# A change to a kernel

A Trainium2 kernel in raw Bass. Each change is traced through the code before it is run; then its result is given, and at the end why.

## The inputs

From the reference program:

~~~python
kernel_name = 'mk_decoder_postln_d2_seqx_r4_4b9cbd'
~~~

The reference program's inputs, by name, type and shape:

~~~text
x: float32 [8, 256, 256]
ctx_768: float32 [8, 77, 192]
L0_attn_Wq: float32 [256, 256]
L0_attn_Wk: float32 [256, 256]
L0_attn_Wv: float32 [256, 512]
L0_attn_Wg: float32 [256, 512]
L0_attn_gk_w1: float32 [256, 16]
L0_attn_gk_w2: float32 [16, 256]
L0_attn_gk_b2: float32 [256]
L0_attn_g_norm_w: float32 [128]
L0_attn_Wo: float32 [512, 256]
L0_xattn_Wq: float32 [256, 256]
L0_xattn_bq: float32 [256]
L0_xattn_Wkv: float32 [512, 192]
L0_xattn_bkv: float32 [512]
L0_xattn_Wo: float32 [256, 256]
L0_xattn_bo: float32 [256]
L0_ffn_Wg: float32 [256, 8]
L0_ffn_W1: float32 [8, 256, 512]
L0_ffn_W2: float32 [8, 256, 512]
L0_ffn_W3: float32 [8, 512, 256]
L1_attn_Wq: float32 [256, 256]
L1_attn_bq: float32 [256]
L1_attn_Wk: float32 [256, 256]
L1_attn_bk: float32 [256]
L1_attn_Wv: float32 [256, 256]
L1_attn_bv: float32 [256]
L1_attn_Wo: float32 [256, 256]
L1_attn_bo: float32 [256]
L1_xattn_Wq: float32 [256, 256]
L1_xattn_bq: float32 [256]
L1_xattn_Wk: float32 [192, 256]
L1_xattn_bk: float32 [256]
L1_xattn_Wv: float32 [192, 256]
L1_xattn_bv: float32 [256]
L1_xattn_Wo: float32 [256, 256]
L1_xattn_bo: float32 [256]
L1_ffn_gate_w: float32 [8, 256]
L1_ffn_w1: float32 [8, 256, 256]
L1_ffn_b1: float32 [8, 256]
L1_ffn_w2: float32 [8, 256, 256]
L1_ffn_b2: float32 [8, 256]
~~~

## The kernel

This version passes the check below. Parts that the changes do not touch are left out, as marked.

~~~python
from contextlib import ExitStack
import numpy as np
import concourse.bass as bass
from concourse import mybir
F32 = mybir.dt.float32
F32R = mybir.dt.float32r
I32 = mybir.dt.int32
BF16 = mybir.dt.bfloat16
ALU = mybir.AluOpType
ACT = mybir.ActivationFunctionType
AX = mybir.AxisListType
P = 128
B, L, D = 8, 256, 256
NT = L // P
KC = D // P
TILES = B * NT
PAIRS = B // 2
M, DC = 77, 192
# ... lines 19 to 24 left out
H, DH = 16, 16
RT = 4
G = H // RT
# ... lines 28 to 30 left out
TILES0 = (2 * TILES * P + E * (P - 1)) // P
CAP = int(1.25 * B * L / E)
ROOM = B * L
PICKS = 2 * B * L
EARLY = TILES - 2 * NT
WBUFS = 3
XBUFS = 4
SURE = -(-(2 * EARLY * P - E * (P - 1)) // P)
TILES1 = E * CAP // P
PAIR1 = 2 * CAP // P
# ... lines 41 to 46 stand in the diff
class Attn:
    def __init__(self, name, before, every, selfattn, clip):
        self.name, self.before, self.every, self.selfattn, self.clip = name, before, every, selfattn, clip
        self.keys = P if selfattn else M
        self.key_tiles = NT if selfattn else 1
        self.nk = self.keys * self.key_tiles
        self.score_units = G if selfattn else NT
        self.exp_units = G if selfattn else KC
    def at(self, n):
        return self.before + self.every * n
    def scores_at(self, n):
        if self is X0:
            return NT * n
        return NT * PAIRS + (G + NT) * n + (0 if self.selfattn else G)
    def exps_at(self, n):
        if self is X0:
            return KC * n
        return KC * PAIRS + (G + KC) * n + (0 if self.selfattn else G)
X0 = Attn("x0", 0, 1, False, False)
S1 = Attn("s1", PAIRS, 2, True, False)
X1 = Attn("x1", PAIRS + 1, 2, False, True)
# ... lines 68 to 76 left out
def cross_stages(c, clip):
    out = [("k", c), ("kz", c), ("v", c), ("va", c), ("turn", c), ("xinT", c), ("q", c), ("qe", c), ("xb", c)]
    for t in range(NT):
        out += [("scores", c, t), ("max", c, t)]
    out += [("split", c), ("nmT", c), ("nmTe", c)]
    for k in range(KC):
        out.append(("ST", c, k))
        if clip:
            out += [("clip", c, k), ("shift", c, k), ("exp", c, k)]
        else:
            out.append(("exp", c, k))
    return out + after_probs(c)
# ... lines 89 to 100 left out
def self_head(c):
    return [(n, c) for n in ("turn", "xinT", "k", "kz", "q", "qe", "v", "va")]
def lockstep(n, stages):
    return [(s, p, n) for s in stages for p in range(2)]
def with_extra(n, stages, extra):
    out = []
    for s in stages:
        out += lockstep(n, [s]) + [(e, 0, n) for e in extra.get(s[0], [])]
    return out
def first_layer():
    out = lockstep(0, [("g_keys",), ("g_low",), ("g_decay",), ("g_z",)])
    for n in range(PAIRS):
        last = n + 1 == PAIRS
        out += with_extra(n, [(s,) for s in ("g_sp", "g_wv", "g_vs", "g_sums", "g_dec", "g_wg", "g_th", "g_scal", "g_gate", "g_gw",
                                             "g_sc", "g_mask", "g_mix", "g_sq", "g_y", "g_rms", "g_nd")],
                          {"g_sp": [("choose",)], "g_mix": [("count",)], "g_y": [("counts",), ("rank",)]} if last else
                          {"g_dec": [("clear",)]} if n == 1 else {})
# ... lines 118 to 125 stand in the diff
        if n + 1 < PAIRS:
            out += lockstep(n + 1, [("g_decay",), ("g_z",)])
        out += lockstep(n, [("o_route",), ("o_logits",), ("store",)])
    return out
def second_layer(n):
# ... lines 131 to 151 stand in the diff
def play(order, stages):
    for (name, *of), p, n in order:
        if name in stages:
            stages[name](p, n, *of)
def build_program(nc, dram, out, early0, sent0, sent1, outs0, outs1):
    with ExitStack() as ctx:
        def sb(name, shape, dt=F32):
            return ctx.enter_context(nc.sbuf_tensor("sb_" + name, shape, dt))
        sems = {}
        def S(name):
            if name not in sems:
                sems[name] = ctx.enter_context(nc.semaphore(name))
            return sems[name]
# ... lines 165 to 167 left out
        headrow = sb("headrow", [P, G, P], BF16)
        identb = sb("identb", [P, P], BF16)
        winmask = sb("winmask", [P, 2, P], BF16)
        tiebreak = sb("tiebreak", [P, TILES, E])
# ... lines 172 to 176 left out
        reset_early = sb("reset_early", [P, E * EARLY])
        reset_late = sb("reset_late", [P, E * (TILES - EARLY)])
        tile_start = sb("tile_start", [P, TILES])
        tile_no = sb("tile_no", [P, TILES0])
        base = sb("base", [P, 2, E])
        limit = sb("limit", [P, E])
# ... lines 183 to 193 stand in the diff
        wts = sb("wts", [P, 2, TILES])
        hot = sb("hot", [P, 2, TILES, E])
        rt = sb("rt", [P, TILES, E])
        masked = sb("masked", [P, TILES, E])
        rank = sb("rank", [P, E * TILES])
        part = sb("part", [P, E * TILES])
        top = sb("top", [P, 8, TILES])
# ... lines 201 to 204 left out
        counts = sb("counts", [P, 2 * E * EARLY])
        keep = sb("keep", [P, 2, TILES])
        slot = sb("slot", [P, 2, TILES])
        place_at = sb("place_at", [P, 2, 2, TILES])
        slot_i = sb("slot_i", [P, 2, TILES], I32)
        owned = sb("owned", [P, TILES0, E])
        table = sb("table", [P, 2, TILES0])
        table_i = sb("table_i", [P, TILES0], I32)
# ... lines 213 to 218 stand in the diff
        WREG = 8192
        wreg = sb("wreg", [P, WREG])
        def view(t, off, dims, rows=P):
            v = t[0:rows, off:off + int(np.prod(dims))]
            if len(dims) == 2:
                v = v.rearrange("p (a b) -> p a b", a=dims[0])
            if len(dims) == 3:
                v = v.rearrange("p (a b c) -> p a b c", a=dims[0], b=dims[1])
            return v
        def place(t, off, end, items):
            got = {}
            for name, dims in items:
                got[name] = view(t, off, dims)
                off += int(np.prod(dims))
            assert off <= end, (off, end)
            return got
        def attn_items(n):
            return [(f"{n}_{w}", (KC, D)) for w in ("wq", "wk")] + [(f"{n}_{w}", (KC, D)) for w in ("wv", "wo")] + \
# ... lines 237 to 243 left out
        COMMON, REGION = 5120, 10752
        arena = sb("arena", [P, 2 * (COMMON + REGION)])
# ... lines 246 to 266 left out
            b["va"] = sb(f"va{p}", [P, NT, H, 2 * DH])
# ... lines 268 to 271 left out
        for k in range(WBUFS):
            w0t.append(type("Weights", (), place(arena, COMMON + 3072 * k, COMMON + REGION, [
                ("all", (3072,)), ])))
            w0t[k].w1, w0t[k].w2, w0t[k].w3 = (view(arena, COMMON + 3072 * k + o, d) for o, d in
                                               ((0, (KC, FH)), (1024, (KC, FH)), (2048, (MC, D))))
        x0t = [sb(f"x0t{k}", [P, D]) for k in range(XBUFS)]
        y0t = [view(arena, 2 * COMMON + REGION + D * k, (D,)) for k in range(XBUFS)]
        for p in range(2):
            o = 2 * COMMON + REGION + D * XBUFS + 1536 * p
            slots0.append(type("Slots", (), place(arena, o, o + 1536, [("xT", (KC, P)), ("sil", (FH,)), ("hT", (MC, P))])))
        x1t, y1t = view(arena, 0, (TILES1, D)), view(arena, TILES1 * D, (TILES1, D))
        xT1 = view(arena, 2 * TILES1 * D, (KC, TILES1 * P))
        o = 3 * TILES1 * D
        for k in range(XBUFS):
            experts1.append(type("Expert", (), place(arena, o, o + 1282, [("w1", (KC, D)), ("w2", (KC, D)), ("b1", (KC,)), ("b2", (D,))])))
            o += 1282
        hid1 = [view(arena, o + KC * CAP * k, (KC, CAP)) for k in range(2)]
# ... lines 289 to 300 stand in the diff
        def halves(ap):
            return ap.rearrange("p (a b) -> p a b", a=2)
        def chunks128(ap):
            return ap.rearrange("p (a b) -> p a b", b=P)
        block = ctx.enter_context(nc.Block())
        def load_weight(eng, n, signal):
            src = dram[n]
            dst = W.get(n, always.get(n))
            if n[-2:] in ("bv", "bo") or n == "a_gn":
                src = src.broadcast_to([P, src.shape[1]])
            if n in ("x0_wk", "x0_wv", "x1_wk", "x1_wv"):
                for k in range(KC):
                    eng.dma_start(dst[0:CC, k, :], src[k * CC:(k + 1) * CC, :]).then_inc(S(signal), 16)
            else:
                eng.dma_start(dst, src).then_inc(S(signal), 16)
# ... lines 316 to 320 left out
        order0 = first_layer()
# ... lines 322 to 328 left out
        def tiles_of(e, gathered):
            first = PAIR1 * (e // 2)
# ... lines 331 to 335 left out
        def parts_of(e):
            out, at = [], 0
            while at < CAP:
                row = CAP * e + at
# ... lines 340 to 349 left out
        def _(sp):
# ... lines 351 to 364 left out
            def send(p, n, layer):
                tile = 4 * n + 2 * p
                sp.wait_ge(S("store"), B * layer + 2 * n + p + 1)
                late = layer or n + 1 == PAIRS
                for rows in (sent1,) if layer else (sent0,) if late else (early0, sent0):
                    to = rows[2 * P * tile:2 * P * (tile + NT), :].rearrange("(t k p) d -> p t k d", p=P, k=2)
# ... lines 371 to 373 left out
            for n in range(1, PAIRS):
                for p in range(2):
                    sp.wait_ge(S(f"h_kv{p}"), 2 * X0.at(n))
# ... lines 377 to 380 left out
            def load_weights(j):
                sp.wait_ge(S("table"), 2 if j >= SURE else 1)
# ... lines 383 to 385 left out
            sp.wait_ge(S("h_res0"), X0.at(PAIRS))
            sp.wait_ge(S("placed"), 1)
# ... lines 388 to 398 left out
            def fetch(p, n):
                first = 2 * L * (2 * n + p)
                sp.dma_start(bufs[p].yg, outs0[first:first + 2 * L, :].rearrange("(t k p) d -> p t k d", p=P, k=2)
                             ).then_inc(S(f"fetched{p}"), 16)
            for k in range(XBUFS):
                sp.wait_ge(S(f"t_out{k}"), 16 * len(range(k, TILES0, XBUFS)))
# ... lines 405 to 408 left out
            for n in range(1, PAIRS):
                for p in range(2):
                    sp.wait_ge(S(f"a_res{p}"), PAIRS + n)
                    fetch(p, n)
                for p in range(2):
                    sp.wait_ge(S(f"h_kv{p}"), 2 * (X1.at(n - 1) + 1))
# ... lines 415 to 419 left out
            for p in range(2):
                sp.wait_ge(S(f"logits{p}"), 2 * PAIRS)
# ... lines 422 to 433 left out
            sp.wait_ge(S("e_out"), 16 * TILES1)
# ... lines 435 to 443 left out
        def _(act):
# ... lines 445 to 467 left out
            def exp(p, n, c, u):
                b = bufs[p]
                act.wait_ge(S(f"h_ST{p}"), c.exps_at(n) + u + 1)
                if c.selfattn:
                    src, dst = bank(p, 0, RT).rearrange("p r k -> p (r k)"), b.PT[:, u, :]
                else:
                    src = bank(p, 0, RT)[0:M].rearrange("p r (g q) -> p g r q", g=2)
                    dst = b.PT[0:M, 2 * u:2 * u + 2, 0:RT * L].rearrange("p g (r q) -> p g r q", r=RT)
                nc.scalar.activation(dst, src, ACT.Exp).then_inc(S(f"h_PT{p}"), 1)
# ... lines 477 to 479 left out
            def onT(p, n, c):
                act.wait_ge(S(f"h_onT_done{p}"), c.at(n) + 1)
                nc.scalar.activation(bufs[p].onT, halves(bank(p, 2)), ACT.Copy).then_inc(S(f"h_onT{p}"), 1)
# ... lines 483 to 530 left out
            stages = {"xinT": xinT, "qe": queries, "nmTe": shifts, "exp": exp, "OT": heads, "onT": onT, "o_T": out_T, "o_logits": out_logits,
# ... lines 532 to 538 left out
            def picks(nth, placed):
                act.wait_ge(S("placed"), placed)
                nc.scalar.activation(raw[:, :], ps[:, 0, 0:P], ACT.Copy).then_inc(S("raw"), 1)
# ... lines 542 to 552 left out
            def outputs0(j):
                act.wait_ge(S("t_y"), j + 1)
                if j >= XBUFS:
                    act.wait_ge(S(f"t_out{j % XBUFS}"), 16 * (j // XBUFS))
                nc.scalar.activation(y0t[j % XBUFS], bank(1, 3)[:, 0:D], ACT.Copy).then_inc(S("t_ys"), 1)
# ... lines 558 to 572 left out
            for e in range(E):
                b = experts1[e % XBUFS]
                act.wait_ge(S(f"t_w{e % XBUFS}"), weights_at(e))
                if e > 1:
                    act.wait_ge(S("e_y"), e - 1)
                for m in range(KC):
                    act.wait_ge(S("e_u"), KC * e + m + 1)
                    nc.scalar.activation(hid1[e % 2][:, m, :], ps[:, 2 + m, 0:CAP], ACT.Silu, bias=b.b1[:, m:m + 1]).then_inc(S("e_h"), 1)
# ... lines 581 to 588 left out
        def _(dve):
# ... lines 590 to 600 left out
            def scale_bias(names, signal):
                for k, n in enumerate(names):
                    ins = v.tensor_scalar(W[n], W[n], QSCALE, None, ALU.mult)
                ins.then_inc(S(signal), 1)
# ... lines 605 to 607 left out
            v.tensor_scalar(W["a_gn"], W["a_gn"], 0.5, None, ALU.mult).then_inc(S("rescaled"), 1)
            def layernorm(n, p, k, src):
# ... lines 610 to 612 left out
                v.bn_stats(b.st1, src[:, 1, :]).then_inc(S(f"{n}_moments{p}"), 1)
# ... lines 614 to 618 left out
                v.tensor_scalar(b.var, b.mv[:, :, 1], EPS, None, ALU.add).then_inc(S(f"{n}_moments{p}"), 1)
# ... lines 620 to 626 left out
            def keys(p, n, c):
                b = bufs[p]
                dve.wait_ge(S(f"h_kv{p}"), 2 * c.at(n) + 1)
                kz = keys_of(c, p)
# ... lines 631 to 654 left out
            def split(p, n, c):
# ... lines 656 to 662 left out
                v.tensor_copy(b.nmb[:, :, 0:G], nm).then_inc(S(f"h_nm{p}"), 1)
                dve.wait_ge(S(f"h_nm{p}"), c.at(n) + 1)
                v.tensor_tensor(b.nmb[:, :, G:2 * G], nm, b.nmb[:, :, 0:G], ALU.subtract).then_inc(S(f"h_nmb{p}"), 1)
# ... lines 666 to 669 left out
            def norm(p, n, c):
# ... lines 671 to 675 left out
                v.tensor_tensor(b.on.rearrange("p t (h x) -> p t h x", h=H), o[:, :, :, 0:DH],
                                b.rec.unsqueeze(3).broadcast_to([P, NT, H, DH]), ALU.mult).then_inc(S(f"h_on{p}"), 1)
            def residual(p, n, c):
# ... lines 679 to 681 left out
                v.tensor_tensor(b.res, halves(bank(p, 3)), b.xb, ALU.add).then_inc(S(f"h_res{p}"), 1)
                layernorm("h", p, c.at(n), b.res)
            def final(p, n, c):
                normalise("h", p, c.at(n), bufs[p].res, bufs[p].xB if c.selfattn else bufs[p].xo)
            def gla_gate(p, n):
                b = bufs[p]
                dve.wait_ge(S(f"gla_act{p}"), GLA_ACT.done("th", n))
                v.scalar_tensor_tensor(out=b.gw, in0=b.th, scalar=1.0, in1=bank(p, 2, 2), op0=ALU.add,
                                       op1=ALU.mult).then_inc(S(f"gla_dve{p}"), 1)
# ... lines 691 to 696 left out
            def sums(p, n):
# ... lines 698 to 705 left out
                dve.wait_ge(S(f"gla_dve{p}"), GLA_DVE.done("G", n))
# ... lines 707 to 711 left out
            def scaled(p, n):
# ... lines 713 to 715 left out
                v.scalar_tensor_tensor(out=b.qd, in0=halves(bank(p, 0)), scalar=GDK ** -0.5, in1=b.Eq,
                                       op0=ALU.mult, op1=ALU.mult).then_inc(S(f"gla_dve{p}"), 1)
# ... lines 718 to 722 left out
            def mask(p, n):
                b = bufs[p]
                dve.wait_ge(S(f"gla_pe{p}"), GLA_PE.done("A", n))
                v.tensor_tensor(b.AT.rearrange("p (h a) s -> p h (a s)", h=GH), bank(p, 0, 4)[:, :, 0:3 * P],
                                causal[:, :, :].rearrange("p a s -> p (a s)").unsqueeze(1).broadcast_to([P, GH, 3 * P]),
                                ALU.mult).then_inc(S(f"gla_dve{p}"), 1)
            def gated(p, n):
                b = bufs[p]
                dve.wait_ge(S(f"gla_act{p}"), GLA_ACT.done("sq", n))
                v.tensor_reduce(b.ms, b.sq.rearrange("p t (h d) -> p (t h) d", h=GH), axis=AX.X, op=ALU.add).then_inc(S(f"gla_dve{p}"), 1)
                dve.wait_ge(S(f"gla_dve{p}"), GLA_DVE.done("ms", n))
                v.tensor_scalar(b.ms, b.ms, EPS, None, ALU.add).then_inc(S(f"gla_dve{p}"), 1)
                dve.wait_ge(S(f"gla_pool{p}"), GLA_POOL.done("gatew", n))
                v.tensor_tensor(b.y, bank(p, 0, 2), b.gw, ALU.mult).then_inc(S(f"gla_dve{p}"), 1)
            def gla_residual(p, n):
                b = bufs[p]
                dve.wait_ge(S(f"gla_pe{p}"), GLA_PE.done("wo", n))
                v.tensor_tensor(b.res, halves(bank(p, 3)), b.xtok, ALU.add).then_inc(S(f"a_res{p}"), 1)
# ... lines 741 to 758 left out
            stages = {"kz": keys, "va": values, "max": maxima, "split": split, "clip": clip, "norm": norm, "res": residual, "final": final,
# ... lines 760 to 762 left out
            def link(ins):
                chain[0] += 1
                ins.then_inc(S("router_chain"), 1)
                dve.wait_ge(S("router_chain"), chain[0])
# ... lines 767 to 770 left out
            def choose(first, last):
# ... lines 772 to 774 left out
                src = logits[:, t, :]
                for k in range(2):
# ... lines 777 to 782 left out
                    if k == 0:
                        link(v.scalar_tensor_tensor(out=masked[:, t, :], in0=hot[:, 0, t], scalar=-BIG, in1=logits[:, t, :],
                                                    op0=ALU.mult, op1=ALU.add))
                        src = masked[:, t, :]
                v.tensor_tensor(masked[:, t, :], hot[:, 0, t], hot[:, 1, t], ALU.add).then_inc(S("chosen"), 1)
            def ranks(first, last, nth, before, total):
# ... lines 789 to 809 left out
                v.tensor_tensor(place_at[:, 0, :, t], slot[:, :, t], place_at[:, 1, :, t], ALU.subtract).then_inc(S("ranked"), 1)
                dve.wait_ge(S("ranked"), nth)
# ... lines 812 to 817 left out
            def owners(first, last, cum, nth, skipped):
                n = last - first
                mine, row, own, no = table[:, 0, 0:n], table[:, 1, 0:n], owned[:, 0:n, :], tile_no[:, 0:n]
# ... lines 821 to 824 left out
                v.tensor_scalar(table_i[:, first:last], mine, float(E - 1), None, ALU.min).then_inc(S("table"), 1)
                dve.wait_ge(S("table"), nth)
# ... lines 827 to 829 left out
                if skipped is not None:
                    link(v.tensor_scalar(row, row, skipped, None, ALU.add))
                link(v.tensor_scalar(perm[:, first:last], row, row_no[:, 0:1], None, ALU.is_equal))
            def table_early():
                link(v.scalar_tensor_tensor(out=cnt[:, 0, :], in0=start[:, 1, :], scalar=float(1 - P), in1=base[:, 0, :],
                                            op0=ALU.add, op1=ALU.subtract))
                tiles_full(cnt[:, 0, :])
                link(v.tensor_tensor_scan(cnt[:, 2, :], ones[:, 0:E], cnt[:, 1, :], 0.0, ALU.mult, ALU.add))
                link(v.tensor_scalar(sure[:, 1:E + 1], cnt[:, 2, :], float(SURE), None, ALU.min))
                link(v.tensor_tensor(whole[:, 0:E], sure[:, 1:E + 1], sure[:, 0:E], ALU.subtract))
                link(v.tensor_tensor(cnt[:, 3, :], stride[:, :], whole[:, 0:E], ALU.subtract))
                owners(0, SURE, sure[:, 1:E + 1], 1, None)
            def table_late():
                tokens(0)
                tiles_full(cnt[:, 0, :])
                link(v.tensor_tensor(cnt[:, 1, :], cnt[:, 1, :], whole[:, 0:E], ALU.subtract))
                link(v.tensor_tensor_scan(cnt[:, 2, :], ones[:, 0:E], cnt[:, 1, :], 0.0, ALU.mult, ALU.add))
                link(v.tensor_tensor(cnt[:, 3, :], whole[:, 1:E + 1], whole[:, 0:E], ALU.subtract))
                link(v.tensor_tensor(cnt[:, 3, :], cnt[:, 3, :], cnt[:, 1, :], ALU.subtract))
                link(v.tensor_tensor(cnt[:, 3, :], cnt[:, 3, :], stride[:, :], ALU.add))
# ... lines 850 to 865 stand in the diff
                                ).then_inc(S("top2"), 1)
                dve.wait_ge(S("exp2"), nth)
                if over_all:
                    link(v.tensor_reduce(top[:, 6, :], rt[:, :, :], axis=AX.X, op=ALU.add))
                else:
                    link(v.tensor_scalar(top[:, 6, :], top[:, 5, :], 1.0, None, ALU.add))
                link(v.reciprocal(wts[:, 0, :], top[:, 6, :]))
                link(v.tensor_tensor(wts[:, 1, :], top[:, 5, :], wts[:, 0, :], ALU.mult))
            def drop():
                pt = view(part, 0, (E, TILES))
                link(v.tensor_scalar(cnt[:, 1, :], cnt[:, 0, :], float(CAP), None, ALU.is_le))
                for k in range(2):
                    link(v.tensor_tensor(pt, by_expert(hot[:, k]), over(cnt[:, 1, :], TILES), ALU.mult))
                    link(v.tensor_reduce(keep[:, k, :], pt.rearrange("p e t -> p t e"), axis=AX.X, op=ALU.add))
                link(v.tensor_tensor(wts[:, :, :], wts[:, :, :], keep[:, :, :], ALU.mult))
            def choose_early(p, n, layer):
                for q in range(2):
                    dve.wait_ge(S(f"logits{q}"), (layer + 1) * PAIRS - 1)
                choose(0, EARLY)
            def counts_early(p, n, layer):
                dve.wait_ge(S("counted"), 2 * layer + 1)
                v.tensor_copy(counts[:, :], bank(0, 1 if layer else 3)[:, 0:2 * E * EARLY]).then_inc(S("counts"), 1)
            def rank_early(p, n, layer):
                dve.wait_ge(S("counts"), layer + 1)
                ranks(0, EARLY, 2 * layer + 1, counts[:, 0:E * EARLY], counts[:, E * EARLY:2 * E * EARLY])
            def choose_late(layer):
                for q in range(2):
                    dve.wait_ge(S(f"logits{q}"), (layer + 1) * PAIRS)
                choose(EARLY, TILES)
            def rank_late(layer):
                dve.wait_ge(S("counted"), 2 * layer + 2)
                n = E * (TILES - EARLY)
# ... lines 898 to 904 stand in the diff
                b, p = slots0[j % 2], j % 2
                dve.wait_ge(S("t_X"), j + 1)
                v.tensor_copy(b.xT, bank(0, 3)[:, 0:D].rearrange("p (k t) -> p k t", k=KC)).then_inc(S("t_xT"), 1)
            def hidden0(j):
                b, p = slots0[j % 2], j % 2
# ... lines 910 to 913 left out
                v.tensor_tensor(b.hT.rearrange("p m t -> p (m t)"), bank(p, 2), b.sil, ALU.mult).then_inc(S("t_h"), 1)
            turned0(0)
            for j in range(TILES0):
                if j + 1 < TILES0:
                    turned0(j + 1)
                hidden0(j)
                if j == LATE_CHOOSE:
                    choose_late(0)
# ... lines 922 to 928 stand in the diff
                    index(idx0[:, SURE:TILES0], ps[:, 4, :], TILES0 - SURE, 2)
                if j == LATE_WEIGHTS:
                    weigh(1, False)
            dve.wait_ge(S("c_weights"), c_loads)
            scale_bias(["s1_bq", "x1_bq"], "rescaled")
            play(head1, stages)
            for order in order1:
# ... lines 936 to 942 stand in the diff
            drop()
            def turned1(e):
                dve.wait_ge(S("e_X"), e + 1)
                tiles = tiles_of(e, True)
                v.tensor_copy(xT1[:, :, P * tiles[0]:P * (tiles[-1] + 1)], ps[:, 0:2, 0:P * len(tiles)]).then_inc(S("e_xT"), 1)
            def outputs1(e):
                dve.wait_ge(S("e_y"), e + 1)
                for tile, row, n, _ in parts_of(e):
                    r = slice(row, row + n)
                    ins = v.tensor_tensor(y1t[r, tile, :], y1_at(e, tile, r),
                                          experts1[e % XBUFS].b2[r, :], ALU.add)
# ... lines 954 to 959 left out
            def mix_second(b):
# ... lines 961 to 975 left out
                v.tensor_scalar(ln[:, :, 8], ln[:, :, 7], EPS, None, ALU.add).then_inc(S("vars"), 1)
# ... lines 977 to 987 left out
        def _(pool):
# ... lines 989 to 993 left out
            def rstd(n, p, k):
                b = bufs[p]
                pool.wait_ge(S(f"{n}_moments{p}"), 3 * (k + 1))
                g.tensor_tensor(b.rstd, b.var, neghalf[:, 0:NT], ALU.pow).then_inc(S(f"{n}_rstd{p}"), 1)
            def attn_rstd(p, n, c):
                rstd("h", p, c.at(n))
            def biased(p, n, c):
                b = bufs[p]
                if c is X1:
                    pool.wait_ge(S(f"h_out{p}"), S1.at(n) + 1)
                else:
                    pool.wait_ge(S(f"a_out{p}"), n + 1 + (PAIRS if c is S1 else 0))
                g.tensor_tensor(b.xb, b.xB if c is X1 else b.xA, W[f"{c.name}_bo"].unsqueeze(1).broadcast_to([P, NT, D]),
                                ALU.add).then_inc(S(f"h_xb{p}"), 1)
            def store(p, n, c):
# ... lines 1009 to 1022 stand in the diff
                    pool.wait_ge(S("cleared"), 16 * 3)
                    pool.wait_ge(S("sent_early"), 16 * 4 * (PAIRS - 1))
                if j == SURE:
                    pool.wait_ge(S("indexed"), 2)
                    pool.wait_ge(S("sent0"), 16 * 2 * B)
                if j >= XBUFS:
                    pool.wait_ge(S("t_X"), j - XBUFS + 1)
                g.indirect_dma_start(x0t[j % XBUFS][:, :], None, (sent0 if j >= SURE else early0)[:, :], bass.IndirectOffsetOnAxis(ap=idx0[:, j:j + 1], axis=0)
                                     ).then_inc(S(f"t_in{j % XBUFS}"), 16)
            def gather_first(p, n):
                for j in range(XBUFS):
                    gather0(j)
            def gla_gate(p, n):
# ... lines 1036 to 1038 left out
                g.tensor_tensor(gw, gw, W["a_gn"].unsqueeze(1).broadcast_to([P, NT * GH, GDV]), ALU.mult).then_inc(S(f"gla_pool{p}"), 1)
            def rms(p, n):
                b = bufs[p]
                pool.wait_ge(S(f"gla_dve{p}"), GLA_DVE.done("mse", n))
                g.tensor_tensor(b.rms, b.ms, neghalf[:, :], ALU.pow).then_inc(S(f"gla_pool{p}"), 1)
                pool.wait_ge(S(f"gla_pool{p}"), GLA_POOL.done("rms", n))
                pool.wait_ge(S(f"gla_dve{p}"), GLA_DVE.done("y", n))
                y = b.y[:, 0, :].rearrange("p (h d) -> p h d", h=GH)
# ... lines 1047 to 1053 stand in the diff
                                     ).then_inc(S(f"t_out{j % XBUFS}"), 16)
                if j + XBUFS < TILES0:
                    gather0(j + XBUFS)
# ... lines 1057 to 1063 stand in the diff
                                         ).then_inc(S(f"t_in{e % XBUFS}"), 16)
            pool.wait_ge(S("indexed"), 3)
            pool.wait_ge(S("sent1"), 16 * 2 * B)
            for e in range(XBUFS):
                gather1(e)
            for e in range(E):
# ... lines 1070 to 1073 left out
                if e + XBUFS < E:
                    gather1(e + XBUFS)
# ... lines 1076 to 1080 left out
        def _(pe):
            mm, tr = nc.tensor.matmul, nc.tensor.transpose
            def turn(p, n, c):
                b = bufs[p]
                if c is X1:
                    pe.wait_ge(S(f"h_out{p}"), S1.at(n) + 1)
                else:
                    pe.wait_ge(S(f"a_out{p}"), n + 1 + (PAIRS if c is S1 else 0))
# ... lines 1089 to 1099 left out
            def project_k(p, n, c):
# ... lines 1101 to 1104 left out
                else:
# ... lines 1106 to 1109 left out
                    else:
                        pe.wait_ge(S(f"a_in{p}"), 64 * PAIRS + 32 * (n + 1))
                    ins = feat(bank(p, 0), W[f"{c.name}_wk"], b.ctxT, CC, M)
                ins.then_inc(S(f"h_kv{p}"), 1)
            def project_q(p, n, c):
                pe.wait_ge(S(f"h_xinT{p}"), c.at(n) + 1)
                if c.selfattn:
                    pe.wait_ge(S(f"logits{p}"), PAIRS + n)
                feat(bank(p, 2 if c.selfattn else 3), W[f"{c.name}_wq"], bufs[p].xinT, P, L).then_inc(S(f"h_q{p}"), 1)
            def project_v(p, n, c):
                b = bufs[p]
                if c.selfattn and n:
                    pe.wait_ge(S(f"h_res{p}"), X1.at(n - 1) + 1)
                if c is X1 and n + 1 == PAIRS and p == 0:
                    pe.wait_ge(S("counts"), 2)
# ... lines 1125 to 1133 left out
            def scores(p, n, c, u):
                b, kz = bufs[p], keys_of(c, p)
# ... lines 1136 to 1141 left out
                if c.selfattn:
# ... lines 1143 to 1146 left out
                    for r in range(RT):
                        ins = mm(bank(p, r)[:, P:P + L], identb[:, :], winmask[:, :, :].rearrange("p a k -> p (a k)"), start=False, stop=True,
                                 skip_group_check=True)
# ... lines 1150 to 1167 left out
            def products(p, n, c, u):
                b, kz = bufs[p], keys_of(c, p)
# ... lines 1170 to 1181 left out
                if c.selfattn:
                    shifted(p, c, (u, u), range(RT), False)
                    for r in range(RT):
                        ins = mm(bank(p, r)[:, P:P + L], identb[:, :], winmask[:, :, :].rearrange("p a k -> p (a k)"), start=False, stop=True,
                                 skip_group_check=True)
# ... lines 1187 to 1194 left out
            def values(p, n, c):
                b = bufs[p]
                pe.wait_ge(S(f"h_PT{p}"), c.exps_at(n) + c.exp_units)
                for g in range(G):
                    for kt in range(c.key_tiles):
                        for r in range(RT):
                            first = r * c.key_tiles * L + kt * L
# ... lines 1202 to 1247 left out
            def gla_decay(p, n):
                b = bufs[p]
                pe.wait_ge(S(f"gla_act{p}"), GLA_ACT.done("g1", n))
                if n:
                    pe.wait_ge(S(f"h_res{p}"), X0.at(n))
# ... lines 1253 to 1289 left out
            def gla_turn(p, n):
                b = bufs[p]
                if n + 1 == PAIRS and p == 0:
                    pe.wait_ge(S("counts"), 1)
# ... lines 1294 to 1301 left out
            def gla_out(p, n):
                b = bufs[p]
                pe.wait_ge(S(f"gla_act{p}"), GLA_ACT.done("yT", n))
                for t in range(NT):
                    for k in range(VC):
                        ins = mm(bank(p, 3)[:, t * D:(t + 1) * D], b.yT[:, t, k * P:(k + 1) * P], W["a_wo"][:, k, :],
                                 start=(k == 0), stop=(k == VC - 1))
                ins.then_inc(S(f"gla_pe{p}"), 1)
            stages = {"turn": turn, "k": project_k, "q": project_q, "v": project_v, "scores": scores, "nmT": shift_rows, "ST": products,
                      "shift": shift, "values": values, "untr": untranspose, "tout": turn_out, "wo": project_out,
                      "o_turn": lambda p, n: turn_result(p, n, X0), "o_route": lambda p, n: route(p, n, r0),
                      "g_keys": gla_keys, "g_decay": gla_decay, "g_wv": gla_values, "g_wg": gla_gates, "g_sc": gla_scores,
                      "g_mix": gla_mix, "g_turn": gla_turn, "g_wo": gla_out}
            def count(nth, to, first, last):
                pe.wait_ge(S("chosen"), nth)
                chosen, n = masked[:, first:last, :].rearrange("p t e -> p (t e)"), E * (last - first)
                mm(to[:, 0:n], causal[:, 0, :], chosen, start=True, stop=True)
# ... lines 1319 to 1350 stand in the diff
                pe.wait_ge(S(f"t_in{j % XBUFS}"), 16 * (j // XBUFS + 1))
                if j < 2:
                    pe.wait_ge(S(f"logits{p}"), PAIRS)
                for k in range(KC):
                    ins = tr(bank(0, 3)[:, k * P:(k + 1) * P], x0t[j % XBUFS][:, k * P:(k + 1) * P], ident[:, :])
                ins.then_inc(S("t_X"), 1)
            def hidden0(j, w, to, signal):
                for m in range(MC):
                    for k in range(KC):
                        ins = mm(to[:, m * P:(m + 1) * P], w[:, k, m * P:(m + 1) * P], slots0[j % 2].xT[:, k, :],
                                 start=(k == 0), stop=(k == KC - 1))
                ins.then_inc(S(signal), 1)
# ... lines 1363 to 1371 left out
            for j in range(TILES0):
# ... lines 1373 to 1376 left out
                if j + 1 < TILES0:
# ... lines 1378 to 1383 left out
                if j == LATE_CHOOSE + 1:
                    count(2, bank(1, 0), EARLY, TILES)
                if j == LATE_HOTS + 1:
                    place_late(0)
                if j == LATE_RAW:
                    by_tile(ps[:, 4, :], perm[:, SURE:TILES0], 2)
            outputs0(TILES0 - 1)
            pe.wait_ge(S("c_weights"), c_loads)
            play(head1, stages)
# ... lines 1393 to 1399 stand in the diff
                if e:
                    pe.wait_ge(S("e_xT"), e)
                for k in range(KC):
                    for i, t in enumerate(tiles):
                        ins = tr(ps[:, k, P * i:P * (i + 1)], x1t[:, t, k * P:(k + 1) * P], ident[:, :])
                ins.then_inc(S("e_X"), 1)
            count(4, bank(1, 0), EARLY, TILES)
            place_late(1)
            by_tile(ps[:, 4, :], ident[:, 0:TILES1], 3)
            turn1(0)
            for e in range(E):
                b = experts1[e % XBUFS]
                if e + 1 < E:
                    turn1(e + 1)
                pe.wait_ge(S(f"t_w{e % XBUFS}"), weights_at(e))
# ... lines 1415 to 1430 left out
def kernel(**inputs):
# ... lines 1432 to 1476 left out
    r = np.arange(P)
    upper = (r[None, :] >= r[:, None]).astype(np.float32)
    d["ident"] = np.eye(P, dtype=np.float32)
    d["identb"] = np.eye(P, dtype=bf)
    d["causal"] = np.stack([upper, upper, np.ones((P, P), np.float32)], 1)
    odd = (r // DH % 2).astype(np.float32)
    d["headmask"] = np.stack([1 - odd, odd], 1)
    part = r % (2 * DH)
    d["headrow"] = np.broadcast_to(((part[:, None] % G == np.arange(G)[None]) & (part[:, None] < 2 * G))[:, :, None], (P, G, P)).astype(bf)
    d["winmask"] = np.stack([np.where(r[None, :] > r[:, None], -BIG, 0), np.where(r[None, :] < r[:, None], -BIG, 0)], 1).astype(bf)
    d["tiebreak"] = np.broadcast_to(E - np.arange(E, dtype=np.float32), (P, TILES, E))
    tiles = np.arange(TILES)
    for n, t in (("early", EARLY), ("late", TILES - EARLY)):
        d["reset_" + n] = np.broadcast_to(np.tile(np.arange(t) > 0, E).astype(np.float32), (P, E * t))
    d["tile_start"] = np.broadcast_to((tiles * P).astype(np.float32), (P, TILES))
    d["tile_no"] = np.broadcast_to(np.arange(TILES0, dtype=np.float32), (P, TILES0))
    d["base"] = np.broadcast_to(np.stack([ROOM * np.arange(E, dtype=np.float32), CAP * np.arange(E, dtype=np.float32)]), (P, 2, E))
    d["limit"] = d["base"][:, 1] + np.float32(CAP)
# ... lines 1495 to 1501 stand in the diff
        t = np.ascontiguousarray(t)
        arrays["in_" + n] = t
        dram[n] = nc.dram_tensor("in_" + n, t.shape, mybir.dt.from_np(t.dtype), kind="ExternalInput").ap()
    out = nc.dram_tensor("out_x", (B, NT, P, D), F32, kind="ExternalOutput").ap()
    sent0, sent1, outs0, outs1 = (nc.dram_tensor(n, (PICKS + TILES1 * P, D), F32, kind="Internal").ap() for n in ("sent0", "sent1", "outs0", "outs1"))
    early0 = nc.dram_tensor("early0", (2 * EARLY * P, D), F32, kind="Internal").ap()
# ... lines 1508 to 1510 left out
~~~

## The check

Each version is built for the chip and then run in the instruction-level simulator with its race detector on. The run must end, and the outputs must be finite and agree with the reference within bounds. A version can fail by a data race, a semaphore race, a deadlock, NaN or inf, wrong values, a read of memory that it has not written, or a refusal by the build. The simulator fills memory that was never written with NaN and refuses most reads of bytes that still belong to an earlier tile.

## Change 1, to the kernel above

~~~diff
--- before.py
+++ after.py
@@ -41,6 +41,7 @@
 HOTS = 2 * EARLY
 LATE_CHOOSE, LATE_RANK, LATE_HOTS, LATE_TABLE, LATE_RAW, LATE_INDEX, LATE_WEIGHTS = 0, 2, 3, 5, 7, 7, 8
 FAR = 128 * P
+CODE = (127 + 7) * P
 CLAMP = 10000.0
 EPS = 1e-5
 BIG = 1e30
@@ -118,8 +119,8 @@
         out += [(("k", X0), 0, n)] + lockstep(n, [("g_turn",), ("g_yT",), ("g_wo",)]) + [(("k", X0), 1, n)]
         out += lockstep(n, [("g_res",), ("g_rstd",), ("g_fin",)])
         out += with_extra(n, cross_stages(X0, False)[1:],
-                          {"xb": [("hots",)], "split": [("table",)], "tout": [("place", 0, HOTS // 2)], "wo": [("place", HOTS // 2, HOTS)],
-                           "res": [("raw",), ("turned",)], "final": [("index",), ("gather",)]} if last else {})
+                          {"split": [("hots",), ("table",)], "tout": [("place",)], "onT": [("raw",)], "wo": [("turned",)],
+                           "res": [("index",)], "rstd": [("gather",)]} if last else {})
         if n + 1 < PAIRS:
             out += lockstep(n + 1, [("g_keys",), ("g_low",)])
         out += lockstep(n, [("o_turn",), ("o_T",)])
@@ -131,21 +132,19 @@
     ahead = lockstep(n + 1, [("mix",), ("mix_rstd",), ("mix_fin",)])
     out = []
     last = n + 1 == PAIRS
-    extra = {"tout": [("count",), ("counts",)]} if last else {}
     for s in self_stages(S1, [("between",)]):
         if s == ("between",):
-            out += [(("choose",), 0, n)] if last else ahead
+            out += [(("rank",), 0, n), (("hots",), 0, n)] if last else ahead
         else:
-            out += with_extra(n, [s], extra)
-    out += with_extra(n, cross_stages(X1, True), {"va": [("rank",)], "xb": [("hots",)], "tout": [("place", 0, HOTS // 2)],
-                                                  "wo": [("place", HOTS // 2, HOTS)]} if last else {})
+            out += lockstep(n, [s])
+    out += with_extra(n, cross_stages(X1, True), {"tout": [("place",)]} if last else {})
     if n + 1 < PAIRS:
         out += lockstep(n + 1, self_head(S1)[:2])
         out.append((("k", S1), 0, n + 1))
         out += lockstep(n, [("o_turn",), ("o_T",)])
         out.append((("k", S1), 1, n + 1))
         out += lockstep(n, [("o_route",), ("o_logits",), ("store",)])
-        out += lockstep(n + 1, self_head(S1)[3:])
+        out += with_extra(n + 1, self_head(S1)[3:], {"kz": [("choose",)], "qe": [("count",), ("counts",)]} if n + 2 == PAIRS else {})
     else:
         out += lockstep(n, [("o_turn",), ("o_T",), ("o_route",), ("o_logits",), ("store",)])
     return out
@@ -183,11 +182,12 @@
         stride = sb("stride", [P, E])
         count_up = sb("count_up", [P, 2, P], BF16)
         row_no = sb("row_no", [P, 1])
+        row_up = sb("row_up", [P, 1])
         nobody = sb("nobody", [P, TILES0])
         zeros = sb("zeros", [P, D])
         always = {"ident": ident, "causal": causal, "headmask": headmask, "headrow": headrow, "identb": identb,
                   "winmask": winmask, "tiebreak": tiebreak, "r0": r0, "r1": r1, "reset_early": reset_early, "reset_late": reset_late, "tile_start": tile_start,
-                  "tile_no": tile_no, "base": base, "limit": limit, "stride": stride, "count_up": count_up, "row_no": row_no, "nobody": nobody}
+                  "tile_no": tile_no, "base": base, "limit": limit, "stride": stride, "count_up": count_up, "row_no": row_no, "row_up": row_up, "nobody": nobody}
         always = {n: t[:] for n, t in always.items()}
         xres = sb("xres", [P, TILES, D])
         logits = sb("logits", [P, TILES, E])
@@ -213,6 +213,7 @@
         perm = sb("perm", [P, TILES0])
         raw = sb("raw", [P, P])
         unused = sb("unused", [P, TILES0])
+        code = sb("code", [P, TILES0], I32)
         idx0 = sb("idx0", [P, TILES0], I32)
         idx1 = sb("idx1", [P, TILES1], I32)
         lnrow = sb("lnrow", [P, B, NT, 12])
@@ -289,12 +290,11 @@
         yg_all = view(arena, o + 2 * KC * CAP, (B * NT, 2, D))
         assert o + 2 * KC * CAP + B * NT * 2 * D <= 2 * (COMMON + REGION)
         def hot_places(layer):
-            spare = [(wreg, WREG - 3064, 15), (arena, 0, 5), (arena, COMMON + REGION, 5)] if layer else \
-                    [(arena, p * (COMMON + REGION) + COMMON + 1536 + 2048 * g + 1024, 5) for p in range(2) for g in range(G)]
-            return [view(t, off + 192 * k, (192,)).bitcast(BF16).rearrange("p (a b) -> p a b", a=3) for t, off, n in spare for k in range(n)][:HOTS]
+            spare = [(wreg, WREG - 2048, 16), (arena, 0, 8)] if layer else [(arena, COMMON + 1536 + 2048 * g + 1024, 8) for g in range(G)]
+            return [view(t, off + P * k, (P,)).bitcast(BF16).rearrange("p (a b) -> p a b", a=2) for t, off, n in spare for k in range(n)][:HOTS]
         hots = [hot_places(layer) for layer in range(2)]
-        late_hots = [[view(t, off + 192 * k, (192,)).bitcast(BF16).rearrange("p (a b) -> p a b", a=3) for k in range(2 * (TILES - EARLY))]
-                     for t, off in ((arena, 2 * COMMON + REGION + D * XBUFS + 2 * 1536), (wreg, WREG - 3064))]
+        late_hots = [[view(t, off + P * k, (P,)).bitcast(BF16).rearrange("p (a b) -> p a b", a=2) for k in range(2 * (TILES - EARLY))]
+                     for t, off in ((arena, 2 * COMMON + REGION + D * XBUFS + 2 * 1536), (wreg, WREG - 2048))]
         ps = ctx.enter_context(nc.psum_tensor("ps", [P, 8, 512], F32))
         def bank(p, n, k=1):
             return ps[:, 4 * p + n, :] if k == 1 else ps[:, 4 * p + n:4 * p + n + k, :]
@@ -850,16 +850,18 @@
                 owners(SURE, TILES0, cnt[:, 2, :], 2, whole[:, 0:1])
             def index(to, src, n, nth):
                 dve.wait_ge(S("turned"), nth)
-                link(v.scalar_tensor_tensor(out=unused[:, 0:n], in0=src[:, 0:n], scalar=0.0, in1=nobody[:, 0:n], op0=ALU.is_equal, op1=ALU.mult))
-                v.scalar_tensor_tensor(out=to, in0=src[:, 0:n], scalar=float(-P), in1=unused[:, 0:n], op0=ALU.add, op1=ALU.add
+                link(v.tensor_scalar(code[:, 0:n], src[:, 0:n].bitcast(I32), 16, None, ALU.logical_shift_right))
+                link(v.scalar_tensor_tensor(out=unused[:, 0:n], in0=code[:, 0:n], scalar=0.0, in1=nobody[:, 0:n], op0=ALU.is_equal, op1=ALU.mult))
+                v.scalar_tensor_tensor(out=to, in0=code[:, 0:n], scalar=float(-CODE), in1=unused[:, 0:n], op0=ALU.add, op1=ALU.add
                                        ).then_inc(S("indexed"), 1)
-            def hots_late(layer, signalled):
-                for i, to in enumerate(late_hots[layer]):
-                    k, t = i % 2, EARLY + i // 2
+            def one_hots(tables, first, signal):
+                for i, to in enumerate(tables):
+                    k, t = i % 2, first + i // 2
                     row, col = place_at[:, 0, k, t:t + 1], place_at[:, 1, k, t:t + 1]
-                    v.tensor_scalar(to[:, 0, :], count_up[:, 1, :], row, None, ALU.is_equal)
-                    v.tensor_scalar(to[:, 1, :], count_up[:, 0, :], col, float(P * (2 * t + k + 1)), ALU.is_equal, ALU.mult)
-                    v.tensor_scalar(to[:, 2, :], count_up[:, 0, :], col, row_no[:, 0:1], ALU.is_equal, ALU.mult).then_inc(S("hot_late"), 1)
+                    v.tensor_scalar(to[:, 0, :], count_up[:, 1, :], row, row_up[:, 0:1], ALU.is_equal, ALU.mult)
+                    v.tensor_scalar(to[:, 1, :], count_up[:, 0, :], col, float(2 ** (2 * t + k)), ALU.is_equal, ALU.mult).then_inc(S(signal), 1)
+            def hots_late(layer):
+                one_hots(late_hots[layer], EARLY, "hot_late")
             def weigh(nth, over_all):
                 v.tensor_tensor(top[:, 4, :], top[:, 2, :], top[:, 0, :], ALU.subtract)
                 v.tensor_tensor(rt[:, :, :], logits[:, :, :], top[:, 0, :].unsqueeze(2).broadcast_to([P, TILES, E]), ALU.subtract
@@ -898,7 +900,7 @@
                 ranks(EARLY, TILES, 2 * layer + 2, ps[:, 4, 0:n], ps[:, 4, n:2 * n])
             def routing(layer):
                 return {"choose": lambda p, n: choose_early(p, n, layer), "counts": lambda p, n: counts_early(p, n, layer),
-                        "rank": lambda p, n: rank_early(p, n, layer)}
+                        "rank": lambda p, n: rank_early(p, n, layer), "hots": lambda p, n: one_hots(hots[layer], 0, "hot")}
             play(order0, stages | routing(0) | {"table": lambda p, n: table_early(),
                                                 "index": lambda p, n: index(idx0[:, 0:SURE], ps[:, 1, :], SURE, 1)})
             def turned0(j):
@@ -922,7 +924,7 @@
                 if j == LATE_RANK:
                     rank_late(0)
                 if j == LATE_HOTS:
-                    hots_late(0, 0)
+                    hots_late(0)
                 if j == LATE_TABLE:
                     table_late()
                 if j == LATE_INDEX:
@@ -936,7 +938,7 @@
                 play(order, stages | routing(1))
             choose_late(1)
             rank_late(1)
-            hots_late(1, 1)
+            hots_late(1)
             index(idx1[:, :], ps[:, 4, :], TILES1, 3)
             tokens(1)
             weigh(2, True)
@@ -1009,14 +1011,6 @@
                 tile = 4 * n + 2 * p
                 pool.wait_ge(S(f"h_out{p}"), c.at(n) + 1)
                 g.tensor_copy(xres[:, tile:tile + NT, :], bufs[p].xo).then_inc(S("store"), 1)
-            def hots_early(p, n, layer):
-                pool.wait_ge(S("ranked"), 2 * layer + 1)
-                for i, to in enumerate(hots[layer]):
-                    k, t = i % 2, i // 2
-                    row, col = place_at[:, 0, k, t:t + 1], place_at[:, 1, k, t:t + 1]
-                    g.tensor_scalar(to[:, 0, :], count_up[:, 1, :], row, None, ALU.is_equal)
-                    g.tensor_scalar(to[:, 1, :], count_up[:, 0, :], col, float(P * (2 * t + k + 1)), ALU.is_equal, ALU.mult)
-                    g.tensor_scalar(to[:, 2, :], count_up[:, 0, :], col, row_no[:, 0:1], ALU.is_equal, ALU.mult).then_inc(S("hot"), 1)
             def gather0(j):
                 if j == 0:
                     pool.wait_ge(S("indexed"), 1)
@@ -1047,7 +1041,7 @@
                 g.tensor_tensor(y, y, b.rms[:, 0:GH].unsqueeze(2).broadcast_to([P, GH, GDV]), ALU.mult).then_inc(S(f"gla_pool{p}"), 1)
             stages = {"rstd": attn_rstd, "xb": biased, "store": lambda p, n: store(p, n, X0), "g_gw": gla_gate, "g_rms": rms,
                       "g_rstd": lambda p, n: rstd("a", p, n), "mix_rstd": lambda p, n: rstd("a", p, n + PAIRS)}
-            play(order0, stages | {"hots": lambda p, n: hots_early(p, n, 0), "gather": gather_first})
+            play(order0, stages | {"gather": gather_first})
             for j in range(TILES0):
                 pool.wait_ge(S("t_ys"), j + 1)
                 g.indirect_dma_start(outs0[:, :], bass.IndirectOffsetOnAxis(ap=idx0[:, j:j + 1], axis=0), y0t[j % XBUFS], None
@@ -1057,7 +1051,7 @@
             pool.wait_ge(S("c_weights"), c_loads)
             play(head1, stages)
             for order in order1:
-                play(order, stages | {"store": lambda p, n: store(p, n, X1), "hots": lambda p, n: hots_early(p, n, 1)})
+                play(order, stages | {"store": lambda p, n: store(p, n, X1)})
             def gather1(e):
                 for j in tiles_of(e, True):
                     g.indirect_dma_start(x1t[:, j, :], None, sent1[:, :], bass.IndirectOffsetOnAxis(ap=idx1[:, j:j + 1], axis=0)
@@ -1319,32 +1313,28 @@
                 mm(to[:, n:2 * n], onemat[:, :], chosen, start=True, stop=True).then_inc(S("counted"), 1)
             def count_early(p, n, layer):
                 if layer:
-                    pe.wait_ge(S("h_on0"), 2 * (S1.at(n) + 1))
+                    pe.wait_ge(S("h_xinT0"), S1.at(n) + 1)
                 else:
                     pe.wait_ge(S("gla_dve0"), GLA_DVE.done("AT", n))
                 count(2 * layer + 1, bank(0, 1 if layer else 3), 0, EARLY)
-            def spread(which, built, last):
-                for i, to in which:
-                    pe.wait_ge(S(built[0]), built[1] + i + 1)
-                    for a in range(2):
-                        ins = mm(ps[:, 0, 0:P], to[:, 0, :], to[:, 1 + a, :], start=(built[0] == "hot" and i == 0 and a == 0),
-                                 stop=(last and i == which[-1][0] and a == 1), skip_group_check=True)
+            def spread(tables, signal, before, opens, closes):
+                for i, to in enumerate(tables):
+                    pe.wait_ge(S(signal), before + i + 1)
+                    ins = mm(ps[:, 0, 0:P], to[:, 0, :], to[:, 1, :], start=(opens and i == 0), stop=(closes and i + 1 == len(tables)),
+                             skip_group_check=True)
                 return ins
-            def place_early(p, n, first, last, layer):
-                if first == 0:
-                    pe.wait_ge(S("h_on0"), 2 * ((X1 if layer else X0).at(n) + 1))
-                ins = spread(list(enumerate(hots[layer]))[first:last], ("hot", HOTS * layer), last == HOTS)
-                if last == HOTS:
-                    ins.then_inc(S("placed"), 1)
+            def place_early(p, n, layer):
+                pe.wait_ge(S("h_on0"), 2 * ((X1 if layer else X0).at(n) + 1))
+                spread(hots[layer], "hot", HOTS * layer, True, not layer).then_inc(S("placed"), 1)
             def place_late(layer):
-                spread(list(enumerate(late_hots[layer])), ("hot_late", 2 * (TILES - EARLY) * layer), True).then_inc(S("placed"), 1)
+                spread(late_hots[layer], "hot_late", 2 * (TILES - EARLY) * layer, not layer, True).then_inc(S("placed"), 1)
             def by_tile(to, tiles, nth):
                 pe.wait_ge(S("raw"), nth)
                 mm(to[:, 0:tiles.shape[1]], raw[:, :], tiles, start=True, stop=True).then_inc(S("turned"), 1)
             def by_tile_early(p, n):
                 by_tile(ps[:, 1, :], perm[:, 0:SURE], 1)
             pe.wait_ge(S("a_first"), first_loads)
-            play(order0, stages | {"count": lambda p, n: count_early(p, n, 0), "place": lambda p, n, i, j: place_early(p, n, i, j, 0),
+            play(order0, stages | {"count": lambda p, n: count_early(p, n, 0), "place": lambda p, n: place_early(p, n, 0),
                                    "turned": by_tile_early})
             def turn0(j):
                 p = j % 2
@@ -1393,7 +1383,7 @@
             for order in order1:
                 play(order, stages | {"o_turn": lambda p, n: turn_result(p, n, X1),
                                       "o_route": lambda p, n: route(p, n + PAIRS, r1), "count": lambda p, n: count_early(p, n, 1),
-                                      "place": lambda p, n, i, j: place_early(p, n, i, j, 1)})
+                                      "place": lambda p, n: place_early(p, n, 1)})
             def turn1(e):
                 tiles = tiles_of(e, True)
                 pe.wait_ge(S(f"t_in{e % XBUFS}"), rows_at(e))
@@ -1495,7 +1485,8 @@
     d["stride"] = np.broadcast_to(np.where(np.arange(E) + 1 < E, ROOM // P, 0).astype(np.float32), (P, E))
     d["count_up"] = np.broadcast_to(np.stack([r, P * r]), (P, 2, P)).astype(bf)
     d["row_no"] = r[:, None].astype(np.float32)
-    d["nobody"] = (PICKS + P + P * (np.arange(TILES0)[None] % TILES1) + r[:, None]).astype(np.float32)
+    d["row_up"] = (P + r[:, None]).astype(np.float32)
+    d["nobody"] = (PICKS + CODE + P * (np.arange(TILES0)[None] % TILES1) + r[:, None]).astype(np.float32)
     nc = bacc.Bacc("TRN2", target_bir_lowering=False, num_devices=1)
     arrays, dram = {}, {}
     for n, t in d.items():
~~~

### Trace

1. Hunks in order.
 - Constant `CODE = 134*128 = 17152`.
 - First layer: `hots`, `table` at split; `place` at tout; `raw` at onT; `turned` at wo; `index` at res; `gather` at rstd.
 - Second layer: `choose`, `count`, `counts` move to the head of the last pair; `rank`, `hots` to "between"; `place` whole at tout.
 - New SBUF `row_up` [128,1] and `code` I32 [128,TILES0].
 - Hot tables become two 128-wide BF16 rows (128 words), at new arena and `wreg` offsets.
 - `index` shifts float bits; `one_hots` on the Vector engine replaces the Pool builder.
 - `count_early` waits `h_xinT0`; `spread` gets `opens`/`closes`; `place_early`/`place_late` rewritten (bank 0, semaphore `placed`).
 - Host: `row_up`, new `nobody`.

2. Does the new code give the same index? A pick from row r, number i = 2t+k, gives (128+r)·2^i. Both factors are exact in bf16 (255 at most; 2^0 to 2^31). The fp32 bits have exponent 134+i and top mantissa bits r, so the shift by 16 gives (134+i)·128+r, and minus `CODE` leaves 128i+r. The old value was 128(i+1)+r−128, the same. First trip: i=0, r=0 gives 0. Middle: i=15, r=5 gives 1925. Last: i=31, r=127 gives 4095. An empty slot gives code 0, then −CODE+PICKS+CODE+…, the old spare row. The encoding closes.

3. Are the operands legal? The shift reads one PSUM input, 4-byte, and writes SBUF I32; the Trainium skill states on its DVE scalar-operand page that logical shifts are exact on raw bits. The next op reads `code` after `link`; its values stay under 2^24. `row` and `row_up` are both fp32 pointer scalars, so they share a dtype, as that page requires. The loading of `row_up` depends on lines left out: `always` and `d` both have it, but the load loop is not printed.

4. Do the first-layer tables collide? HOTS = 24 (EARLY = 12). Tables lie at COMMON+1536+2048g+1024, eight of 128 words, filling the second 1024 words of each 2048 chunk, g = 0 to 2. `exp` for X0 writes `0:RT*L` = 0:1024 of each chunk, assuming `PT` is that layout (its lines are left out). `load_weights` reuses the area only after `sp.wait_ge(S("placed"), 1)`. That closes as far as the printed lines go.

5. Is there a deadlock in the first layer? The tensor engine issues tout p0, tout p1, place, wo p0, wo p1, turned. Place waits on `hot` 24, built at split. The scalar engine issues onT p0 and p1 before `raw`, which waits on `placed`; wo has its onT; `turned` waits on `raw`; `index` waits on `turned` after both residuals; Pool signals both rstd before the gather waits on `indexed`. No cycle appears. Moving `gather` from final to rstd leaves Pool's order alone, because `final` is no Pool stage.

6. Second-layer count: it writes bank(0,1) at qe. Can S1's v overwrite it before `counts` reads it? Its bank is left out, but it waits on `h_res` of the previous cross layer, which releases bank 3. Scores write bank(0,1) later; their waits are left out. The tables at `wreg` and arena 0:1024 are now written at "between", before X1; the occupants of those bytes are left out too. Both remain open, without a finding.

7. Accumulation in bank 0. The old flag was `start=(built[0] == "hot" and i == 0 and a == 0)`, so late tables never started a group, in either layer. The new late call is `spread(late_hots[layer], "hot_late", ..., not layer, True)`. For layer 0, `opens` is True, and the first late matmul has start=True on `ps[:, 0, 0:P]`. For layer 1 it is False, and the late tables add onto the early ones.

8. Does layer 0 need the early picks still in bank 0 at that moment? With E = 8 (consistent with `PAIR1 = 2*CAP//P` = 5; the E line is left out), SURE = ceil((2·12·128 − 8·127)/128) = ceil(16.06) = 17. The early tiles carry 24·128 = 3072 picks, and the 17 sure tiles consume 17·128 = 2176. So 896 early picks lie in rows that only the late index covers. `table_late` confirms it: `owners(SURE, TILES0, cnt[:, 2, :], 2, whole[:, 0:1])` skips only the whole early tiles, and `by_tile(ps[:, 4, :], perm[:, SURE:TILES0], 2)` takes the other rows from the second `raw`. For any E here, a partly filled tile is of this kind.

9. Do the late tables carry those picks as well? `one_hots(late_hots[layer], EARLY, "hot_late")` builds i = 0 to 7, t = 12, 12, 13, … 15. Early tiles t = 0 to 11 are absent. The Trainium skill's PSUM page says a first_mm matmul clears the bank's written bits and overwrites its output, and matmuls without it then accumulate. The first late matmul covers all 128 rows and 128 columns, so every early pick becomes 0 before late matmuls 1 to 7 add theirs.

10. Might another matmul have wiped bank 0 before, making this harmless? Late count and late index use bank(1,0); turns use bank(0,3), outputs bank(1,3), hidden bank(p,1) and bank(p,2). The former version passes with no start on its late tables, so it relied on the early values surviving; by step 8 they cannot be dispensed with.

11. Following the loss: the second `raw` copy holds only 1024 late picks. The 896 lost slots give code 0, so `idx0` names spare rows from PICKS upward. Their gather and their scatter to `outs0` stay in bounds (PICKS + TILES1·128 rows). The rows of `outs0` below PICKS belonging to those picks are never scattered to. Then `fetch` loads `outs0[first:first + 2 * L, :]`, every pick's row, into `yg`. `outs0` is an Internal DRAM tensor with no other printed writer, so those rows are NaN in the simulator, and `fetch` reads them. Any zero fill in lines left out would make it finite but wrong instead.

12. Weighing: the restarted group in `place_late(0)` is certain on every schedule. The unseen occupants of the second layer's tables are only a possibility, and come later. The access itself is ordered and in bounds, so the forecast is that the loss shows as NaN carried from unwritten `outs0` rows, with an unwritten-read report or wrong values as the lesser alternatives.

Verdict before the run: it produces NaN or inf (chance of passing: 6 in 100).

### Result

The version produced NaN or inf.

~~~text
NonfiniteError: outs0 has 46080 nan elements, 35.15625%
~~~

## Trying a fix

Steps 7 to 11 found it: `place_late(0)` restarts the group. The message's 46080 elements are 180 rows of 256, or 35.15625% of the 512 rows in one `fetch` of `outs0`. Late tables must accumulate in both layers; only that call's `not layer` prevents it.

~~~diff
--- before.py
+++ after.py
@@ -1328,5 +1328,5 @@
                 spread(hots[layer], "hot", HOTS * layer, True, not layer).then_inc(S("placed"), 1)
             def place_late(layer):
-                spread(late_hots[layer], "hot_late", 2 * (TILES - EARLY) * layer, not layer, True).then_inc(S("placed"), 1)
+                spread(late_hots[layer], "hot_late", 2 * (TILES - EARLY) * layer, False, True).then_inc(S("placed"), 1)
             def by_tile(to, tiles, nth):
                 pe.wait_ge(S("raw"), nth)
~~~

With no start on the late tables, bank 0 keeps the early picks and the second `raw` holds every code, so each needed row of `outs0` gets its scatter. The former version accumulated the same way. No memory or count is added. The risk is a fault hidden until now in the second layer: the earlier count in bank(0,1), or the new tables in `wreg` and the arena, whose other users are left out. Chance of passing: 83 in 100.

The patched version passed the check.

The run confirms that the restart was the fault and that passing False cures it; the patched version was not run on a chip. The patch adds no order and gives up no part of the change, and the layer 1 call already had False. The second-layer risks in the forecast rested on left-out lines, and the check reported none.

## Why change 1 failed

The rule that decides the case is on the Trainium skill's PSUM page: a first_mm matmul clears the bank's written bits over the quadrants it writes and overwrites its output, while later matmuls without it add where the bit is set. Before the change, the test `built[0] == "hot"` kept the start flag off the late tables in both layers, so the early sum survived. A chip would be harmed too (not run): by the same rule it loses those picks and fetches rows of `outs0` that this kernel never wrote.

The trace in hindsight. Step 7 decided it, with steps 8 to 11 carrying the loss to `outs0`. The recount agrees: 24·128 = 3072, 17·128 = 2176, a difference of 896, and 8·128 = 1024 late picks.

Step 11's doubt about a hidden zero fill is settled: the message reports NaN in `outs0`. The patched version, which differs from the failing one in one flag, also shows that step 6's banks and table places and step 3's `row_up` load pass the check in the simulator. Steps 3, 4 and 6 rested on left-out lines, and step 8 took E = 8, whose line is left out.

To carry over. When a PSUM sum is built over several calls, work out the start flag of each call for every value of its parameters, and check whether what the sum held before a start is still needed afterwards.
